# A change to a kernel

A Trainium2 kernel in raw Bass. Each change is traced through the code before it is run; then its result is given, and at the end why.

## The inputs

From the reference program:

~~~python
kernel_name = 'mk_gps_d1_gnn_r8_a39a78'
~~~

The reference program's inputs, by name, type and shape:

~~~text
x: float32 [6250, 256]
src: int32 [100000]
dst: int32 [100000]
L0_gnn_W: float32 [256, 256]
L0_gnn_conv_bias: float32 [256]
L0_gnn_ln_weight: float32 [256]
L0_gnn_ln_bias: float32 [256]
L0_gnn_prelu_a: float32 [1]
L0_mix_t: float32 [4]
L0_mix_w_qkv: float32 [256, 384]
L0_mix_mem_kv: float32 [2, 4, 32, 4]
L0_mix_w_out: float32 [128, 256]
L0_mix_b_out: float32 [256]
L0_mix_g_out: float32 [256]
L0_mix_g_pre: float32 [256]
L0_ffn_gamma: float32 [256]
L0_ffn_beta: float32 [256]
L0_ffn_Wr: float32 [256, 8]
L0_ffn_br: float32 [8]
L0_ffn_W1: float32 [8, 256, 512]
L0_ffn_b1: float32 [8, 512]
L0_ffn_W2: float32 [8, 512, 256]
L0_ffn_b2: float32 [8, 256]
~~~

## The kernel

This version passes the check below. Parts that the changes do not touch are left out, as marked.

~~~python
import concourse.bass as bass
from concourse import mybir
from contextlib import ExitStack
f32, i32, bf16, f16 = mybir.dt.float32, mybir.dt.int32, mybir.dt.bfloat16, mybir.dt.float16
i16 = mybir.dt.int16
ALU, ACT, AX = mybir.AluOpType, mybir.ActivationFunctionType, mybir.AxisListType
P = 128
N, E, D = 6250, 100000, 256
NX, HID, EPS = 8, 512, 1e-5
HEADS, DH, MEM = 4, 32, 4
KC = D // P
HC = HID // P
T = -(-N // P)
TAIL = N - (T - 1) * P
NP = T * P
GC = 4
GE = GC * P
NG = -(-E // GE)
GH = NG // 2
# ... lines 20 to 28 stand in the diff
DWB = (5, 5, 6, 7, 8, 8, 8, 9)
DW = max(DWB)
# ... lines 31 to 35 left out
GQ = NG - ND
FIRST = (1 - GQ) % 4
ZR = 6
WC = 2
NWC = -(-T // WC)
ACCW = N + P
assert ACCW >= (N // WIN + 1) * WIN and ND < GH and NG == 2 * GH and NG == 4 * T and NC % (2 * OHC) == 0 and T % 4 == 1
PADNODE = 8191
SW = -(-N // WIN)
NTILE = (2 * N + NX * (P - 1)) // P
NSTEP = NTILE + 1
assert (NTILE - 1) % 4 == 0
IB = 7
NB = 7
assert 2 * T == 2 * NB * IB
ZS = 16
UN = 4
U = T // UN
W1ROW = KC * HID + HC
PIECE = 250
NPIECE = N // PIECE
SPAN = 2 * PIECE
NSPAN = -(-N // SPAN)
assert NPIECE * PIECE == N
SLAB = 4 * P
NSLAB = -(-T // 4)
NPAIR = -(-T // 2)
def build(nc, a_x, a_src, a_dst, a_gw, a_cb, a_lnw, a_lnb, a_pre, a_wqkv, a_mk, a_mv, a_wout, a_bout,
          a_gout, a_gpre, a_gamma, a_beta, a_wr, a_br, a_w1, a_w2, a_b2, a_out):
    table = nc.dram_tensor("table", (N, D), f32, kind="Internal").ap()
    outside = nc.dram_tensor("outside", (P, NC), f32, kind="Internal").ap()
    ntable = nc.dram_tensor("ntable", (N, D + 2), f32, kind="Internal").ap()
    dflat = nc.dram_tensor("dflat", (NP,), f32, kind="Internal").ap()
    with ExitStack() as ctx:
        def sb(name, shape, dt=f32):
            return ctx.enter_context(nc.sbuf_tensor(name, shape, dt))
        def semaphore(phase, name):
            phase.append(nc.alloc_semaphore(name))
            return phase[-1]
# ... lines 75 to 77 left out
        R1 = sb("R1", [P, T * D])
        R2 = sb("R2", [P, KC * NP])
        R3 = sb("R3", [P, KC * ACCW])
        RG = sb("RG", [P, 4 * W1ROW])
        x_all = R1[:, 0:T * D].rearrange("p (t f) -> p t f", f=D)
        zT = R2[:, :].rearrange("p (k n) -> p k n", k=KC)
# ... lines 84 to 93 left out
        acc = R3[:, :].rearrange("p (k n) -> p k n", k=KC)
        grows = RG[:, 0:16 * D].rearrange("p (s f) -> p s f", f=D)
        dstrel = sb("dstrel", [P, NG + 1, GC])
# ... lines 97 to 102 left out
        srci = sb("srci", [P, NG, GC], i32)
        base_i = sb("base_i", [1, NG], i32)
        off_i = sb("off_i", [1, GC, GH], i32)
        first_i = sb("first_i", [1, GH], i32)
# ... lines 107 to 110 left out
        zrow = sb("zrow", [P, ZR, D])
        vsl = sb("vsl", [P, 2, P + 1])
        flag_i = sb("flag_i", [1, 1], i32)
        ident = sb("ident", [P, P])
        ones = sb("ones", [P, P])
        tri = sb("tri", [P, P])
        iwin = sb("iwin", [P, P])
        valid = sb("valid", [P, 1])
        negbig = sb("negbig", [P, 1])
        wqkv = sb("wqkv", [P, KC, 384])
        gpre = sb("gpre", [P, KC])
        gamma = sb("gamma", [P, KC])
        beta = sb("beta", [P, KC])
        wr = sb("wr", [P, KC, NX])
# ... lines 125 to 133 left out
        deg = sb("deg", [P, T])
        dinv = sb("dinv", [P, T])
        rstd = sb("rstd", [P, T])
        zs_s = sb("zs_s", [P, T])
        zs_b = sb("zs_b", [P, T])
        cq = sb("cq", [P, T])
        x1s = sb("x1s", [P, T])
        x1b = sb("x1b", [P, T])
        ssq = sb("ssq", [P, T])
        sa = sb("sa", [P, T])
        sc = sb("sc", [P, T])
        sd = sb("sd", [P, T])
        slot = sb("slot", [P, 4, D])
# ... lines 147 to 154 left out
        ps = [ctx.enter_context(nc.psum_tensor(f"ps{i}", [P, 512], f32)) for i in range(8)]
        def window(k):
            return ps[k][:, 0:KC * WIN].rearrange("p (h w) -> p h w", h=KC)
        class Chain:
            def __init__(self, eng, s, start=0):
                self.eng, self.s, self.n = eng, s, start
            def done(self, ins):
# ... lines 162 to 188 stand in the diff
        least, cut, bad = (sb(name, [P, GC]) for name in ("least", "cut", "bad"))
        inblk = S_t[:, :, :, :].rearrange("p s c w -> p (s c w)")[:, 500:500 + P]
        isd = sb("isd", [P, 2])
        iokey_i = S_t[:, :, :, :].rearrange("p s c w -> p (s c w)").bitcast(i32)[:, 0:T * DW]
# ... lines 193 to 237 stand in the diff
                                 a_x[lo * P:hi * P, :].rearrange("(t p) f -> p t f", p=P)).then_inc(x_in[k], 16)
                sp.dma_start(x_all[0:TAIL, T - 1, :], a_x[(T - 1) * P:N, :]).then_inc(x_in[6], 16)
                for d_, s_ in (
                    (wqkv[:, :, :], a_wqkv.rearrange("(k p) n -> p k n", p=P)),
                    (gpre[:, :], a_gpre.rearrange("(p k) -> p k", k=KC)),
                    (gamma[:, :], a_gamma.rearrange("(p k) -> p k", k=KC)),
# ... lines 244 to 247 left out
                    (gout[:, :], a_gout.unsqueeze(0).to_broadcast([P, D])),
                    (pre[:, :], a_pre.unsqueeze(0).to_broadcast([P, 1])),
                    (brr[:, :], a_br.unsqueeze(0).to_broadcast([P, NX])),
# ... lines 251 to 281 stand in the diff
                    if t >= UN:
                        act.wait_ge(sum_ok, t - UN + 1)
                    act.activation(slot[:, t % UN, :], x_all[:, t, :], ACT.Copy,
                                   accum_out=total_x[:, t:t + 1]).then_inc(sum_ok, 1)
                def squares(t, u):
                    act.wait_ge(sum_ok, t + (T + 2 - UN))
                    act.activation(slot[:, u, :], x_all[:, bass.ds(t, 1), :].rearrange("p a f -> p (a f)"),
                                   ACT.Square, bias=negmean[:, bass.ds(t, 1)],
                                   accum_out=ssq[:, bass.ds(t, 1)]).then_inc(sum_ok, 1)
                for t in range(T):
                    sums(t)
                act.wait_ge(sum_ok, T)
                act.activation(negmean, total_x, ACT.Copy, scale=-1.0 / D).then_inc(sum_ok, 1)
                act.wait_ge(sum_ok, T + 1)
                with nc.scalar.Fori(0, U) as i:
# ... lines 297 to 325 stand in the diff
                def step(ins):
                    nonlocal n
# ... lines 328 to 459 stand in the diff
                ch.done(nc.vector.tensor_tensor(bad[h, :], bad[h, :], cut[h, :], ALU.add))
                ch.done(nc.vector.scalar_tensor_tensor(cut[h, :], bad[h, :], -1e5, least[h, :], ALU.mult, ALU.add))
# ... lines 462 to 488 stand in the diff
                ch.done(nc.vector.tensor_scalar(slowT[:, ND:NG, :], dstrel[:, ND:NG, :], float(WIN), -1e6, ALU.is_lt,
                                                ALU.mult))
                ch.done(nc.vector.tensor_tensor(slowT, slowT, dT, ALU.add))
# ... lines 492 to 550 stand in the diff
        mrow = slotb[:, 0, 0:P]
# ... lines 552 to 591 left out
        def block_rows(b):
# ... lines 593 to 601 stand in the diff
            key_ok = semaphore(phase, "a_chunk_onehots")
# ... lines 603 to 613 left out
            v_ok = semaphore(phase, "a_values_copied")
# ... lines 615 to 634 left out
            xb_ok = semaphore(phase, "a_x_plus_norm")
# ... lines 636 to 645 left out
            def _(sp):
# ... lines 647 to 659 left out
                for q in range(-2, GQ - 2):
# ... lines 661 to 664 left out
                    if q == B1 + 6:
                        sp.wait_ge(dr_ok, 1)
                        sp.dma_start(dflat.rearrange("(t p) -> t p", p=P), ksl[0:T, 0, :]).then_inc(dr_out, 16)
                sp.wait_ge(dr_out, 16)
                sp.wait_ge(blk_t, NDB - 1)
                sp.dma_start(dall, dflat[0:N].unsqueeze(0).to_broadcast([P, N])).then_inc(da_in, 16)
                sp.wait_ge(pe_done, GQ - 2)
                sp.dma_start(gw, a_gw.rearrange("(k p) n -> p k n", p=P)).then_inc(late, 16)
                for dest, source in ((cbf, a_cb), (lnwf, a_lnw), (lnbf, a_lnb)):
                    sp.dma_start(dest[:, :], source.rearrange("(k p) -> p k", p=P),
                                 allow_slow_non_contiguous=True).then_inc(late, 16)
                sp.wait_ge(late, 16 * 4)
# ... lines 677 to 683 stand in the diff
                        s = 4 * ((q + FIRST) % 4) + c
                        nc.gpsimd.indirect_dma_start(
                            out=grows[:, s, :], out_offset=None, in_=table,
                            in_offset=bass.IndirectOffsetOnAxis(ap=srci[:, ND + q, c:c + 1], axis=0),
                        ).then_inc(got[s], 16)
# ... lines 689 to 752 left out
                def flip(t):
                    pe.wait_ge(q_n, t + 1)
                    if t >= 1:
                        pe.wait_ge(qt_ok, t)
                    nc.tensor.transpose(psT, ksl[:, t % 2, :], ident[:, :]).then_inc(qt_ps, 1)
# ... lines 758 to 885 left out
                def onehots(q):
                    if q >= 2:
                        v.wait_ge(pe_done, q - 1)
                    nc.vector.tensor_tensor(
                        S_t[:, q % 2, :, :], dstrel[:, ND + q, :].unsqueeze(2).to_broadcast([P, GC, WIN]),
                        iwin[:, 0:WIN].unsqueeze(1).to_broadcast([P, GC, WIN]), ALU.is_equal).then_inc(s_ok, 1)
# ... lines 892 to 1097 left out
        phase = []
# ... lines 1099 to 1208 left out
        NR = 4
# ... lines 1210 to 1226 left out
        phase = []
        with nc.Block(no_gpsimd_drain=True) as block:
# ... lines 1229 to 1237 left out
            af_ok = semaphore(phase, "r_affine_slab")
# ... lines 1239 to 1247 left out
            n_ok = semaphore(phase, "r_n_ready")
            keep = [semaphore(phase, f"r_n_kept{k}") for k in range(NR)]
# ... lines 1250 to 1255 left out
            pl = semaphore(phase, "r_pool_order")
# ... lines 1257 to 1261 left out
            inv_ok = semaphore(phase, "r_inverse_psum")
# ... lines 1263 to 1266 left out
            nw_ok = semaphore(phase, "r_row_weights_joined")
            psW = [ps[0], ps[1]]
# ... lines 1269 to 1276 stand in the diff
                def store_x1(h):
                    lo, hi = 4 * h, min(4 * h + 4, T)
                    sp.wait_ge(x_ok, -(-hi // 2))
                    if hi < T:
                        sp.dma_start(a_out[lo * P:hi * P, :].rearrange("(t p) f -> p t f", p=P),
                                     o_all[:, lo:hi, :]).then_inc(x1_out[h // W1H], 16)
                    else:
                        sp.dma_start(a_out[lo * P:N, :], o_all[0:TAIL, lo, :]).then_inc(x1_out[h // W1H], 16)
# ... lines 1285 to 1360 left out
                def flip(p):
                    pe.wait_ge(x_ok, p + 1)
                    if p >= 2:
                        pe.wait_ge(f_ok, p - 1)
                    for u, t in enumerate(pair(p)):
                        for k in range(KC):
                            last = nc.tensor.transpose(psF[p % 2][:, (KC * u + k) * P:(KC * u + k + 1) * P],
                                                       o_all[:, t, k * P:(k + 1) * P], ident[:, :])
                    last.then_inc(f_ps, 1)
# ... lines 1370 to 1677 left out
        phase = expert_phase
        with nc.Block(no_gpsimd_drain=True) as block:
            x_in = [semaphore(phase, f"e_x{k}") for k in range(4)]
# ... lines 1681 to 1709 left out
                def flip(t, s, turn):
                    pe.wait_ge(x_in[s], turn * 16 + 16)
                    pe.wait_ge(u_ok, t + 1)
                    for k in range(KC):
                        last = nc.tensor.transpose(psX[s % 2][:, k * P:(k + 1) * P], xr[:, s, k * P:(k + 1) * P],
                                                   ident[:, :])
                    last.then_inc(xt_ps, 1)
# ... lines 1717 to 1872 left out
~~~

## The check

Each version is built for the chip and then run in the instruction-level simulator with its race detector on. The run must end, and the outputs must be finite and agree with the reference within bounds. A version can fail by a data race, a semaphore race, a deadlock, NaN or inf, wrong values, a read of memory that it has not written, or a refusal by the build. The simulator fills memory that was never written with NaN and refuses most reads of bytes that still belong to an earlier tile.

## Change 1, to the kernel above

~~~diff
--- before.py
+++ after.py
@@ -20,9 +20,11 @@
 WIN = 96
 NC = NG * GC
 OHC = 14
-OHB = NC // OHC
+AHC = 28
+OHB = NC // AHC
 OHR = 4
-assert OHB % OHR == 0
+ECOL = E // P
+assert OHB % OHR == 0 and ECOL < NC and E - ECOL * P <= P
 DBLK = ((0, 27), (27, 38), (38, 46), (46, 53), (53, 59), (59, 65), (65, 70), (70, 75))
 ND = DBLK[-1][1]
 NDB = len(DBLK)
@@ -162,27 +164,28 @@
                 self.n = self.n + 1
                 ins.then_inc(self.s, 1)
                 self.eng.wait_ge(self.s, self.n)
-        dst_ld = R3[:, 0:1024].bitcast(i32).rearrange("p (h e) -> p h e", h=2)
-        src_ld = R3[:, 1024:2048].bitcast(i32).rearrange("p (h e) -> p h e", h=2)
-        dstf = R3[:, 2048:3072].rearrange("p (h e) -> p h e", h=2)
-        relf = R3[:, 3072:4096].rearrange("p (h e) -> p h e", h=2)
-        srcf = R3[:, 4096:5120].rearrange("p (h e) -> p h e", h=2)
-        tmpf = R3[:, 5120:6144].rearrange("p (h e) -> p h e", h=2)
-        dT = R3[:, 6144:6144 + NC].rearrange("p (g c) -> p g c", c=GC)
-        dTi = R3[:, 7000:7000 + NC].bitcast(i32)
-        hiI = R3[:, 7800:7800 + NC].bitcast(i32)
-        loI = R3[:, 8600:8600 + NC].bitcast(i32)
-        hiB = R3[:, 9400:9400 + NC // 2].bitcast(bf16)
-        loB = R3[:, 9800:9800 + NC // 2].bitcast(bf16)
-        iox = RG[:, 0:P * OHC // 2].bitcast(bf16).rearrange("p (j c) -> p j c", c=OHC)
-        ohlo = [R2[:, 1250 * k:1250 * k + P * OHC // 2].bitcast(bf16).rearrange("p (j c) -> p j c", c=OHC)
+        zflat = zrow[:, :, :].rearrange("p s f -> p (s f)")
+        sflat = slot[:, :, :].rearrange("p s f -> p (s f)")
+        dst_ld = zflat[:, 0:1024].bitcast(i32).rearrange("p (h e) -> p h e", h=2)
+        dstf = zflat[:, 0:1024].rearrange("p (h e) -> p h e", h=2)
+        src_ld = R3[:, 0:1024].bitcast(i32).rearrange("p (h e) -> p h e", h=2)
+        srcf = R3[:, 0:1024].rearrange("p (h e) -> p h e", h=2)
+        ends = R3[:, 1024:1024 + NC].bitcast(i32)
+        hiI = R3[:, 2000:2000 + NC].bitcast(i32)
+        loI = R3[:, 3000:3000 + NC].bitcast(i32)
+        hiB = R3[:, 4000:4000 + NC // 2].bitcast(bf16)
+        loB = R3[:, 4500:4500 + NC // 2].bitcast(bf16)
+        relf = RG[:, 0:1024].rearrange("p (h e) -> p h e", h=2)
+        tmpf = sflat[:, 0:1024].rearrange("p (h e) -> p h e", h=2)
+        dT = RG[:, 2048:2048 + NC].rearrange("p (g c) -> p g c", c=GC)
+        slowT = RG[:, 2848:2848 + NC].rearrange("p (g c) -> p g c", c=GC)
+        iox = RG[:, 0:P * AHC // 2].bitcast(bf16).rearrange("p (j c) -> p j c", c=AHC)
+        ohlo = [R2[:, 2500 * k:2500 * k + P * AHC // 2].bitcast(bf16).rearrange("p (j c) -> p j c", c=AHC)
                 for k in range(OHR)]
-        ohhi = [R2[:, 1250 * k + 900:1250 * k + 900 + T * OHC // 2].bitcast(bf16).rearrange("p (j c) -> p j c", c=OHC)
+        ohhi = [R2[:, 2500 * k + 1800:2500 * k + 1800 + T * AHC // 2].bitcast(bf16).rearrange("p (j c) -> p j c", c=AHC)
                 for k in range(OHR)]
-        slowT = R3[:, 10200:10200 + NC].rearrange("p (g c) -> p g c", c=GC)
         zeroB = slotb[:, 0, 0:P // 2].bitcast(bf16)
-        zslot = RG[:, 0:ZS * D].rearrange("p (s f) -> p s f", s=ZS)
-        root3, val3, tmp3 = (RG[:, 3560 + 3 * T * k:3560 + 3 * T * (k + 1)] for k in range(3))
+        root3, val3, tmp3 = (RG[:, 3660 + 3 * T * k:3660 + 3 * T * (k + 1)] for k in range(3))
         negmean, total_x = sd[:, :], sa[:, :]
         iwin_i = slotb[:, 1, 0:P].bitcast(i32)
         cols = sb("cols", [P, 16])
@@ -193,45 +196,76 @@
         FULL = GH * GE
         TWICE = 2 * FULL - E
         assert 0 <= TWICE < GE
+        ZD, ZA = 3, 2
+        ZG = ZD + ZA
+        NZG = -(-(T - 1) // ZG)
+        def dve_tiles(g):
+            return [t for t in range(g * ZG, min(g * ZG + ZG, T)) if t % ZG < ZD]
+        def act_tiles(g):
+            return [t for t in range(g * ZG, min(g * ZG + ZG, T)) if t % ZG >= ZD]
+        def made(tiles, t):
+            return sum(len(tiles(g)) for g in range(t // ZG)) + len([u for u in tiles(t // ZG) if u <= t])
+        def pair(p):
+            return range(2 * p, min(2 * p + 2, T))
+        EARLY = 2
+        POOLED = 6
+        later = []
+        got = [semaphore(later, f"a_rows{k}") for k in range(16)]
         phase = []
         with nc.Block(no_gpsimd_drain=True) as block:
             pads = semaphore(phase, "p_pads")
+            w_end = semaphore(phase, "p_edge_ends_in")
             d_in = semaphore(phase, "p_dst_in")
             e_in = semaphore(phase, "p_src_in")
-            st_sum = semaphore(phase, "p_variance")
-            st_inv = semaphore(phase, "p_stat_inverse")
-            st_ok = semaphore(phase, "p_stats_ready")
             x_in = [semaphore(phase, f"p_x_in{k}") for k in range(7)]
             w_in = semaphore(phase, "p_weights_in")
-            const = semaphore(phase, "p_const")
+            iw_ok = semaphore(phase, "p_iota")
+            id_ok = semaphore(phase, "p_identity")
+            blk_in = semaphore(phase, "p_block_masks")
+            twice = semaphore(phase, "p_doubles_padded")
             dv = semaphore(phase, "p_dve_order")
             pl = semaphore(phase, "p_pool_order")
-            rel_ok = semaphore(phase, "p_rel_ready")
+            iox_ok = semaphore(phase, "p_wide_iota")
+            hi_ok = semaphore(phase, "p_tile_numbers")
+            hb_ok = semaphore(phase, "p_tile_numbers_short")
+            cast_ok = semaphore(phase, "p_edges_cast")
             tr_ok = semaphore(phase, "p_transposed")
             tr_ev = semaphore(phase, "p_transposed_copied")
-            bt_ok = semaphore(phase, "p_base_transposed")
+            rt_ok = semaphore(phase, "p_offsets_transposed")
+            rel_ev = semaphore(phase, "p_offsets_copied")
             least_ok = semaphore(phase, "p_chunk_least")
             first_ok = semaphore(phase, "p_block_first")
+            rel_ok = semaphore(phase, "p_offsets_ready")
+            col_ok = semaphore(phase, "p_bases_ready")
+            bt_ok = semaphore(phase, "p_base_transposed")
             oh_ok = semaphore(phase, "p_onehots_ready")
             oh_free = semaphore(phase, "p_onehots_free")
             deg_ok = semaphore(phase, "p_deg_ready")
             slow_ok = semaphore(phase, "p_outside_ready")
             slow_out = semaphore(phase, "p_outside_stored")
-            root_in = semaphore(phase, "p_root_in")
-            root_ok = semaphore(phase, "p_root_done")
+            sum_ok = semaphore(phase, "p_sums")
+            p_in = semaphore(phase, "p_product_in")
+            p_root = semaphore(phase, "p_product_root")
             aff_ok = semaphore(phase, "p_affine_ready")
-            z_ok = semaphore(phase, "p_z_ready")
-            sum_ok = semaphore(phase, "p_sums")
-            iox_ok = semaphore(phase, "p_wide_iota")
+            val_ok = semaphore(phase, "p_values_ready")
+            root_ok = semaphore(phase, "p_roots_ready")
+            inv_ok = semaphore(phase, "p_inverse_roots")
+            zd_ok = semaphore(phase, "p_z_by_vector")
+            za_ok = semaphore(phase, "p_z_by_scalar")
+            tw = semaphore(phase, "p_table_written")
             zt_ps = semaphore(phase, "p_zT_psum")
             zt_ok = semaphore(phase, "p_zT_copied")
-            tw = [semaphore(phase, f"p_table{k}") for k in range(4)]
+            own_p = semaphore(phase, "p_own_rows_by_pool")
             @block.sync
             def _(sp):
+                sp.dma_start(ends[:, 0:ECOL], a_dst[0:P * ECOL].rearrange("(p e) -> p e", e=ECOL)).then_inc(w_end, 16)
                 for src_, dst_, sem_ in ((a_dst, dst_ld, d_in), (a_src, src_ld, e_in)):
                     for h, at in enumerate((0, E - FULL)):
                         sp.dma_start(dst_[0:GH, h, :], src_[at:at + FULL].rearrange("(p e) -> p e", e=GE)).then_inc(sem_, 16)
-                sp.wait_ge(pads, 1)
+                    if sem_ is d_in:
+                        sp.wait_ge(pads, 1)
+                        sp.dma_start(ends[0:E - P * ECOL, ECOL:ECOL + 1],
+                                     a_dst[P * ECOL:E].rearrange("(p e) -> p e", e=1)).then_inc(w_end, 16)
                 for k in range(7):
                     lo, hi = 7 * k, min(7 * k + 7, T - 1)
                     sp.dma_start(x_all[:, lo:hi, :],
@@ -251,31 +285,39 @@
                     (mk[:, :], a_mk), (mvv[:, :], a_mv),
                 ):
                     sp.dma_start(d_, s_).then_inc(w_in, 16)
+                for g in range(NZG):
+                    lo, hi = g * ZG, min(g * ZG + ZG, T - 1)
+                    sp.wait_ge(zd_ok, made(dve_tiles, hi - 1))
+                    sp.wait_ge(za_ok, made(act_tiles, hi - 1))
+                    sp.dma_start(table[lo * P:hi * P, :].rearrange("(t p) f -> p t f", p=P),
+                                 x_all[:, lo:hi, :]).then_inc(tw, 16)
+                sp.wait_ge(zd_ok, made(dve_tiles, T - 1))
+                sp.wait_ge(za_ok, made(act_tiles, T - 1))
+                sp.dma_start(table[(T - 1) * P:N, :], x_all[0:TAIL, T - 1, :]).then_inc(tw, 16)
                 sp.wait_ge(slow_ok, 1)
                 sp.dma_start(outside, slowT.rearrange("p g c -> p (g c)")).then_inc(slow_out, 16)
-                def write(q, h):
-                    sp.wait_ge(z_ok, q * 4 + 4)
-                    sp.dma_start(table[bass.ds(q * (4 * P), 4 * P), :].rearrange("(t p) f -> p t f", p=P),
-                                 zslot[:, 4 * h:4 * h + 4, :]).then_inc(tw[h], 16)
-                with nc.sync.Fori(0, T // ZS) as i:
-                    for h in range(4):
-                        write(i * 4 + h, h)
-                sp.wait_ge(z_ok, T)
-                sp.dma_start(table[(T - 1) * P:N, :], zslot[0:TAIL, 0, :]).then_inc(tw[0], 16)
-                for h in range(4):
-                    sp.wait_ge(tw[h], 16 * (T // ZS + (1 if h == 0 else 0)))
+                sp.wait_ge(slow_out, 16)
+                sp.wait_ge(tw, 16 * (NZG + 1))
+                sp.wait_ge(w_in, 16 * 12)
             @block.scalar
             def _(act):
-                for n, dest in enumerate((dT, dstrel, srci)):
+                act.wait_ge(iw_ok, 1)
+                act.activation(iox[:, :, :], iwin[:, :].unsqueeze(2).to_broadcast([P, P, AHC]),
+                               ACT.Copy).then_inc(iox_ok, 1)
+                act.wait_ge(hi_ok, 1)
+                act.activation(hiB, hiI, ACT.Copy).then_inc(hb_ok, 1)
+                h = slice(0, GH)
+                act.wait_ge(e_in, 16 * 2)
+                act.activation(srcf[h, :, :], src_ld[h, :, :], ACT.Copy).then_inc(cast_ok, 1)
+                act.wait_ge(twice, 1)
+                act.activation(dstf[h, :, :], dst_ld[h, :, :], ACT.Copy).then_inc(cast_ok, 1)
+                def turned_out(dest, bank, h):
+                    return act.activation(dest[:, h * GH:(h + 1) * GH, :].rearrange("p g c -> p c g"),
+                                          ps[bank][:, 0:GC * GH].rearrange("p (c g) -> p c g", c=GC), ACT.Copy)
+                for n, dest in enumerate((srci, dT)):
                     for h in range(2):
                         act.wait_ge(tr_ok, 2 * n + h + 1)
-                        act.activation(dest[:, h * GH:(h + 1) * GH, :].rearrange("p g c -> p c g"),
-                                       ps[2 * n + h][:, 0:GC * GH].rearrange("p (c g) -> p c g", c=GC),
-                                       ACT.Copy).then_inc(tr_ev, 1)
-                    if n == 0:
-                        act.wait_ge(const, 3)
-                        act.activation(iox[:, :, :], iwin[:, :].unsqueeze(2).to_broadcast([P, P, OHC]),
-                                       ACT.Copy).then_inc(iox_ok, 1)
+                        turned_out(dest, 2 * n + h, h).then_inc(tr_ev, 1)
                 def sums(t):
                     if t % 7 == 0 and t // 7 < 7:
                         act.wait_ge(x_in[t // 7], 16 * (2 if t // 7 == 6 else 1))
@@ -297,29 +339,27 @@
                     for u in range(UN):
                         squares(i * UN + u, u)
                 squares(T - 1, 0)
-                act.wait_ge(root_in, 1)
-                act.activation(root3[:, 0:2 * T], val3[:, 0:2 * T], ACT.Sqrt).then_inc(root_ok, 1)
-                act.wait_ge(root_in, 2)
-                act.activation(root3[:, 2 * T:3 * T], deg[:, :], ACT.Sqrt).then_inc(root_ok, 1)
+                act.wait_ge(p_in, 1)
+                act.activation(zs_s[:, :], zs_b[:, :], ACT.Sqrt).then_inc(p_root, 1)
                 act.wait_ge(aff_ok, 1)
-                def z_tiles(q, h, turn):
-                    if not (isinstance(turn, int) and turn == 0):
-                        act.wait_ge(tw[h], turn * 16)
-                        act.wait_ge(zt_ps, q * 4 - 12)
-                    for u in range(4):
-                        act.activation(zslot[:, 4 * h + u, :],
-                                       x_all[:, bass.ds(q * 4 + u, 1), :].rearrange("p a f -> p (a f)"),
-                                       ACT.Identity, bias=zs_b[:, bass.ds(q * 4 + u, 1)],
-                                       scale=zs_s[:, bass.ds(q * 4 + u, 1)]).then_inc(z_ok, 1)
-                for h in range(4):
-                    z_tiles(h, h, 0)
-                with nc.scalar.Fori(1, T // ZS) as i:
-                    for h in range(4):
-                        z_tiles(i * 4 + h, h, i)
-                act.wait_ge(tw[0], T // ZS * 16)
-                act.wait_ge(zt_ps, T - ZS)
-                act.activation(zslot[:, 0, :], x_all[:, T - 1, :], ACT.Identity, bias=zs_b[:, T - 1:T],
-                               scale=zs_s[:, T - 1:T]).then_inc(z_ok, 1)
+                for g in range(NZG):
+                    for t in act_tiles(g):
+                        act.activation(x_all[:, t, :], x_all[:, t, :], ACT.Identity, bias=zs_b[:, t:t + 1],
+                                       scale=zs_s[:, t:t + 1]).then_inc(za_ok, 1)
+                act.wait_ge(val_ok, 1)
+                act.activation(root3, val3, ACT.Sqrt).then_inc(root_ok, 1)
+                def turned_z(p):
+                    n = len(pair(p)) * P
+                    act.wait_ge(zt_ps, p + 1)
+                    act.activation(zT[:, :, 2 * p * P:2 * p * P + n],
+                                   ps[p % 4][:, 0:KC * n].rearrange("p (k n) -> p k n", k=KC), ACT.Copy).then_inc(zt_ok, 1)
+                for p in range(NPAIR // 2):
+                    turned_z(p)
+                for h in range(2):
+                    act.wait_ge(rt_ok, h + 1)
+                    turned_out(dstrel, 4 + h, h).then_inc(rel_ev, 1)
+                for p in range(NPAIR // 2, NPAIR):
+                    turned_z(p)
             @block.gpsimd
             def _(pool):
                 n = 0
@@ -328,132 +368,179 @@
                     n += 1
                     ins.then_inc(pl, 1)
                     pool.wait_ge(pl, n)
+                step(nc.gpsimd.iota(iwin_i, pattern=[[1, P]], base=0, channel_multiplier=0))
+                step(nc.gpsimd.tensor_copy(iwin[:, :], iwin_i))
+                pool.sem_inc(iw_ok, 1)
                 step(nc.gpsimd.memset(ident[:, :], 0.0))
                 step(nc.gpsimd.affine_select(out=ident[:, :], in_=ident[:, :], compare_op=ALU.not_equal, fill=1.0,
                                              base=0, pattern=[[-1, P]], channel_multiplier=1))
-                pool.sem_inc(const, 1)
+                pool.sem_inc(id_ok, 1)
+                pool.wait_ge(d_in, 16 * 2)
+                nc.gpsimd.memset(dst_ld[0:1, 1, 0:TWICE], PADNODE).then_inc(twice, 1)
                 step(nc.gpsimd.memset(ones[:, :], 1.0))
                 step(nc.gpsimd.memset(inblk, 0.0))
                 for a, b in DBLK:
                     step(nc.gpsimd.tensor_copy(inblk[:, a:b], ident[:, a:a + 1].to_broadcast([P, b - a])))
                 step(nc.gpsimd.affine_select(out=isd[:, 0:1], in_=ones[:, 0:1], compare_op=ALU.is_gt, fill=0.0,
                                              base=ND, pattern=[[0, 1]], channel_multiplier=-1))
-                pool.sem_inc(const, 1)
                 step(nc.gpsimd.memset(isd[:, 1:2], 1.0))
                 for _, g1, d in reversed(RUNS):
                     step(nc.gpsimd.affine_select(out=isd[:, 1:2], in_=isd[:, 1:2], compare_op=ALU.is_ge,
                                                  fill=float(-(-WIN // d)), base=-g1, pattern=[[0, 1]], channel_multiplier=1))
-                step(nc.gpsimd.iota(iwin_i, pattern=[[1, P]], base=0, channel_multiplier=0))
-                step(nc.gpsimd.tensor_copy(iwin[:, :], iwin_i))
-                pool.sem_inc(const, 1)
+                pool.sem_inc(blk_in, 1)
                 step(nc.gpsimd.affine_select(out=tri[:, :], in_=ones[:, :], compare_op=ALU.is_gt, fill=0.0,
                                              base=0, pattern=[[1, P]], channel_multiplier=-1))
                 step(nc.gpsimd.affine_select(out=valid[:, :], in_=ones[:, 0:1], compare_op=ALU.is_gt, fill=0.0,
                                              base=TAIL, pattern=[[0, 1]], channel_multiplier=-1))
                 step(nc.gpsimd.iota(iokey_i, pattern=[[1, T * DW]], base=0, channel_multiplier=0))
                 step(nc.gpsimd.tensor_copy(iokey[:, :], iokey_i))
-                pool.sem_inc(const, 1)
-                var, two = sc[:, :], slice(0, 2 * T)
-                pool.wait_ge(sum_ok, 2 * T + 1)
-                step(nc.gpsimd.tensor_scalar(var, ssq[:, :], 1.0 / D, None, ALU.mult))
-                step(nc.gpsimd.tensor_scalar(val3[:, 0:T], var, EPS, None, ALU.add))
-                pool.sem_inc(st_sum, 1)
-                pool.wait_ge(st_inv, 1)
-                step(nc.gpsimd.tensor_tensor(val3[:, T:2 * T], val3[:, T:2 * T], var, ALU.mult))
-                step(nc.gpsimd.tensor_scalar(val3[:, T:2 * T], val3[:, T:2 * T], float(D), 1e-24, ALU.mult, ALU.max))
-                pool.sem_inc(root_in, 1)
                 pool.wait_ge(w_in, 16 * 12)
                 for k in range(KC):
                     step(nc.gpsimd.tensor_scalar(wqkv[:, k, :], wqkv[:, k, :], gpre[:, k:k + 1], None, ALU.mult))
-                step(nc.gpsimd.tensor_scalar(negbig[:, :], valid[:, :], 1e30, -1e30, ALU.mult, ALU.add))
-                pool.wait_ge(st_inv, 2)
-                step(nc.gpsimd.tensor_tensor(tmp3[:, two], root3[:, two], root3[:, two], ALU.mult))
-                step(nc.gpsimd.tensor_tensor(tmp3[:, two], tmp3[:, two], val3[:, two], ALU.mult))
-                step(nc.gpsimd.tensor_scalar(tmp3[:, two], tmp3[:, two], -0.5, 1.5, ALU.mult, ALU.add))
+                pool.wait_ge(inv_ok, 1)
+                step(nc.gpsimd.tensor_tensor(tmp3, root3, root3, ALU.mult))
+                step(nc.gpsimd.tensor_tensor(tmp3, tmp3, val3, ALU.mult))
+                step(nc.gpsimd.tensor_scalar(tmp3, tmp3, -0.5, 1.5, ALU.mult, ALU.add))
                 step(nc.gpsimd.tensor_tensor(rstd[:, :], root3[:, 0:T], tmp3[:, 0:T], ALU.mult))
+                step(nc.gpsimd.tensor_tensor(cq[:, :], root3[:, T:2 * T], tmp3[:, T:2 * T], ALU.mult))
+                step(nc.gpsimd.tensor_tensor(dinv[:, :], root3[:, 2 * T:3 * T], tmp3[:, 2 * T:3 * T], ALU.mult))
                 step(nc.gpsimd.tensor_tensor(x1b[:, :], negmean, rstd[:, :], ALU.mult))
-                step(nc.gpsimd.tensor_tensor(cq[:, :], root3[:, T:2 * T], tmp3[:, T:2 * T], ALU.mult))
-                pool.sem_inc(st_ok, 1)
                 step(nc.gpsimd.tensor_scalar(x1s[:, :], rstd[:, :], 1.0, None, ALU.add))
+                step(nc.gpsimd.tensor_tensor(sc[:, :], deg[:, :], dinv[:, :], ALU.mult))
                 step(nc.gpsimd.tensor_scalar(cq[:, :], cq[:, :], float(D) ** 0.5, None, ALU.mult))
-                pool.wait_ge(aff_ok, 1)
-                step(nc.gpsimd.tensor_tensor(sc[:, :], deg[:, :], dinv[:, :], ALU.mult))
                 step(nc.gpsimd.tensor_tensor(cq[:, :], cq[:, :], sc[:, :], ALU.mult))
-                pool.wait_ge(slow_out, 16)
-                nc.gpsimd.memset(acc[:, :, N:ACCW], 0.0).then_inc(pl, 1)
-                def own_rows(t):
-                    pool.wait_ge(zt_ok, t + 5)
-                    nc.gpsimd.tensor_copy(acc[:, :, bass.ds(t * P, P)], zT[:, :, bass.ds(t * P, P)]).then_inc(pl, 1)
-                with nc.gpsimd.Fori(0, U) as i:
-                    for u in range(0, UN, 2):
-                        own_rows(i * UN + u)
-                pool.wait_ge(zt_ok, T + 4)
-                nc.gpsimd.tensor_copy(acc[:, :, (T - 1) * P:N], zT[:, :, (T - 1) * P:N]).then_inc(pl, 1)
-                pool.wait_ge(pl, n + 2 + U * UN // 2)
+                step(nc.gpsimd.memset(acc[:, :, N:ACCW], 0.0))
+                for p in range(POOLED):
+                    pool.wait_ge(zt_ok, p + 1)
+                    nc.gpsimd.tensor_copy(acc[:, :, 2 * p * P:(2 * p + 2) * P],
+                                          zT[:, :, 2 * p * P:(2 * p + 2) * P]).then_inc(own_p, 1)
+                pool.wait_ge(tw, 16 * (NZG + 1))
+                pool.wait_ge(tr_ev, 2)
+                pool.wait_ge(rt_ok, 2)
+                for q in range(EARLY):
+                    for c in range(GC):
+                        s = 4 * ((q + FIRST) % 4) + c
+                        nc.gpsimd.indirect_dma_start(
+                            out=grows[:, s, :], out_offset=None, in_=table,
+                            in_offset=bass.IndirectOffsetOnAxis(ap=srci[:, ND + q, c:c + 1], axis=0),
+                        ).then_inc(got[s], 16)
+                pool.wait_ge(own_p, POOLED)
             @block.tensor
             def _(pe):
                 pe.sem_inc(oh_free, OHR)
-                pe.sem_inc(zt_ok, 4)
-                pe.wait_ge(const, 1)
-                for n, arr in enumerate((dstf, relf, srcf)):
-                    if n == 1:
-                        pe.wait_ge(const, 2)
-                        pe.wait_ge(least_ok, 1)
-                        nc.tensor.matmul(ps[6][0:GH, 500:501], inblk[0:GH, 0:GH], least[0:GH, 0:1], start=True,
-                                         stop=True).then_inc(first_ok, 1)
-                    pe.wait_ge(rel_ok, n + 1)
+                pe.wait_ge(id_ok, 1)
+                for n, arr in enumerate((srcf, dstf)):
+                    pe.wait_ge(cast_ok, n + 1)
                     for h in range(2):
                         for c in range(GC):
                             last = nc.tensor.transpose(ps[2 * n + h][:, c * GH:(c + 1) * GH],
                                                        arr[0:GH, h, c * P:(c + 1) * P], ident[0:GH, 0:GH])
                         last.then_inc(tr_ok, 1)
-                pe.wait_ge(rel_ok, 4)
-                for k in range(4):
-                    nc.tensor.transpose(ps[6][0:1, k * GH:(k + 1) * GH], cols[0:GH, k:k + 1], ident[0:GH, 0:GH])
-                pe.wait_ge(tr_ev, 1)
-                for k in range(GC + 1):
-                    last = nc.tensor.transpose(ps[0][0:1, k * GH:(k + 1) * GH], cols[0:GH, 4 + k:5 + k],
-                                               ident[0:GH, 0:GH])
-                last.then_inc(bt_ok, 1)
                 pe.wait_ge(oh_ok, 1)
                 nc.tensor.matmul(ps[7][:, 0:T], zeroB, zeroB[:, 0:T], start=True, stop=False)
                 with nc.tensor.Fori(0, OHB // OHR) as i:
                     for k in range(OHR):
                         pe.wait_ge(oh_ok, i * OHR + (k + 2))
-                        for c in range(OHC):
+                        for c in range(AHC):
                             last = nc.tensor.matmul(ps[7][:, 0:T], ohlo[k][:, :, c], ohhi[k][:, :, c],
                                                     start=False, stop=False)
                         last.then_inc(oh_free, 1)
                 nc.tensor.matmul(ps[7][:, 0:T], zeroB, zeroB[:, 0:T], start=False, stop=True).then_inc(deg_ok, 1)
-                def flip(t, u):
-                    pe.wait_ge(z_ok, t + 1)
-                    pe.wait_ge(zt_ok, t + 1)
-                    for k in range(KC):
-                        last = nc.tensor.transpose(ps[u % 4][:, k * P:(k + 1) * P], zslot[:, u, k * P:(k + 1) * P],
-                                                   ident[:, :])
+                def flip(p):
+                    pe.wait_ge(zd_ok, made(dve_tiles, pair(p)[-1]))
+                    pe.wait_ge(za_ok, made(act_tiles, pair(p)[-1]))
+                    if p >= 4:
+                        pe.wait_ge(zt_ok, p - 3)
+                    n = len(pair(p)) * P
+                    for u, t in enumerate(pair(p)):
+                        for k in range(KC):
+                            last = nc.tensor.transpose(ps[p % 4][:, k * n + u * P:k * n + (u + 1) * P],
+                                                       x_all[:, t, k * P:(k + 1) * P], ident[:, :])
                     last.then_inc(zt_ps, 1)
-                with nc.tensor.Fori(0, T // ZS) as i:
-                    for u in range(ZS):
-                        flip(i * ZS + u, u)
-                flip(T - 1, 0)
+                pe.wait_ge(tr_ev, 4)
+                for p in range(8):
+                    flip(p)
+                pe.wait_ge(blk_in, 1)
+                pe.wait_ge(least_ok, 1)
+                nc.tensor.matmul(ps[6][0:GH, 500:501], inblk[0:GH, 0:GH], least[0:GH, 0:1], start=True,
+                                 stop=True).then_inc(first_ok, 1)
+                for p in range(8, 12):
+                    flip(p)
+                pe.wait_ge(rel_ok, 1)
+                for h in range(2):
+                    for c in range(GC):
+                        last = nc.tensor.transpose(ps[4 + h][:, c * GH:(c + 1) * GH], relf[0:GH, h, c * P:(c + 1) * P],
+                                                   ident[0:GH, 0:GH])
+                    last.then_inc(rt_ok, 1)
+                for p in range(12, 18):
+                    flip(p)
+                pe.wait_ge(col_ok, 1)
+                for k in range(4):
+                    nc.tensor.transpose(ps[6][0:1, k * GH:(k + 1) * GH], cols[0:GH, k:k + 1], ident[0:GH, 0:GH])
+                for k in range(GC + 1):
+                    last = nc.tensor.transpose(ps[7][0:1, k * GH:(k + 1) * GH], cols[0:GH, 4 + k:5 + k],
+                                               ident[0:GH, 0:GH])
+                last.then_inc(bt_ok, 1)
+                for p in range(18, NPAIR):
+                    flip(p)
             @block.vector
             def _(v):
+                nc.vector.memset(ends[:, ECOL:NC], PADNODE).then_inc(pads, 1)
                 nc.vector.memset(x_all[:, T - 1, :], 0.0).then_inc(pads, 1)
                 nc.vector.memset(dstrel[:, NG, :], -1.0)
                 nc.vector.memset(zeroB, 0.0).then_inc(oh_ok, 1)
                 ch = Chain(v, dv)
-                v.wait_ge(d_in, 16 * 2)
                 h = slice(0, GH)
-                ch.done(nc.vector.memset(dst_ld[0:1, 1, 0:TWICE], PADNODE))
-                ch.done(nc.vector.tensor_copy(dstf[h, :, :], dst_ld[h, :, :]))
-                v.sem_inc(rel_ok, 1)
-                ch.done(nc.vector.tensor_reduce(cols[h, 0:2], dstf[h, :, :], AX.X, ALU.min))
+                v.wait_ge(w_end, 16 * 2)
+                ch.done(nc.vector.tensor_scalar(hiI, ends, 7, None, ALU.arith_shift_right))
+                v.sem_inc(hi_ok, 1)
+                ch.done(nc.vector.tensor_scalar(loI, ends, P - 1, None, ALU.bitwise_and))
+                ch.done(nc.vector.tensor_copy(loB, loI))
+                v.wait_ge(hb_ok, 1)
+                v.wait_ge(iox_ok, 1)
+                def onehots(m, k):
+                    v.wait_ge(oh_free, m + 1)
+                    lo = loB[:, bass.ds(m * AHC, AHC)].unsqueeze(1)
+                    hi = hiB[:, bass.ds(m * AHC, AHC)].unsqueeze(1)
+                    nc.vector.tensor_tensor(ohlo[k], lo.to_broadcast([P, P, AHC]), iox, ALU.is_equal)
+                    nc.vector.tensor_tensor(ohhi[k], hi.to_broadcast([P, T, AHC]), iox[:, 0:T, :],
+                                            ALU.is_equal).then_inc(oh_ok, 1)
+                with nc.vector.Fori(0, OHB // OHR) as i:
+                    for k in range(OHR):
+                        onehots(i * OHR + k, k)
+                v.wait_ge(sum_ok, 2 * T + 1)
+                ve, norm = val3[:, 0:T], val3[:, T:2 * T]
+                nc.vector.tensor_scalar(sc[:, :], ssq[:, :], 1.0 / D, None, ALU.mult)
+                ch.done(nc.vector.tensor_scalar(ve, ssq[:, :], 1.0 / D, EPS, ALU.mult, ALU.add))
+                ch.done(nc.vector.reciprocal(norm, ve))
+                ch.done(nc.vector.tensor_tensor(norm, norm, sc[:, :], ALU.mult))
+                ch.done(nc.vector.tensor_scalar(norm, norm, float(D), 1e-24, ALU.mult, ALU.max))
+                v.wait_ge(cast_ok, 2)
                 ch.done(nc.vector.tensor_reduce(least[h, :], dstf[h, 0, :].rearrange("p (c e) -> p c e", c=GC), AX.X,
                                                 ALU.min))
                 v.sem_inc(least_ok, 1)
-                ch.done(nc.vector.tensor_scalar(relf[h, 1, :], dstf[h, 1, :], cols[h, 1:2], None, ALU.subtract))
+                v.wait_ge(deg_ok, 1)
+                prod, inv, fix = zs_b[:, :], zs_s[:, :], sc[:, :]
+                ch.done(nc.vector.scalar_tensor_tensor(prod, ps[7][:, 0:T], 1.0, ve, ALU.add, ALU.mult))
+                v.sem_inc(p_in, 1)
+                nc.vector.tensor_scalar(deg[:, :], ps[7][:, 0:T], 1.0, None, ALU.add)
+                ch.done(nc.vector.tensor_scalar(val3[:, 2 * T:3 * T], ps[7][:, 0:T], 1.0, None, ALU.add))
+                v.sem_inc(val_ok, 1)
+                v.wait_ge(p_root, 1)
+                ch.done(nc.vector.reciprocal(inv, inv))
+                ch.done(nc.vector.tensor_tensor(fix, inv, inv, ALU.mult))
+                ch.done(nc.vector.tensor_tensor(fix, fix, prod, ALU.mult))
+                ch.done(nc.vector.tensor_scalar(fix, fix, -0.5, 1.5, ALU.mult, ALU.add))
+                ch.done(nc.vector.tensor_tensor(inv, inv, fix, ALU.mult))
+                ch.done(nc.vector.tensor_tensor(zs_b[:, :], negmean, zs_s[:, :], ALU.mult))
+                v.sem_inc(aff_ok, 1)
+                for g in range(NZG):
+                    for t in dve_tiles(g):
+                        nc.vector.tensor_scalar(x_all[:, t, :], x_all[:, t, :], zs_s[:, t:t + 1], zs_b[:, t:t + 1],
+                                                ALU.mult, ALU.add).then_inc(zd_ok, 1)
                 v.wait_ge(first_ok, 1)
                 ch.done(nc.vector.tensor_copy(cols[h, 8:9], ps[6][0:GH, 500:501]))
+                ch.done(nc.vector.tensor_reduce(cols[h, 0:2], dstf[h, :, :], AX.X, ALU.min))
                 ch.done(nc.vector.tensor_scalar(cols[h, 4:8], least[h, :], cols[h, 8:9], None, ALU.subtract))
                 ch.done(nc.vector.tensor_scalar(bad[h, :], cols[h, 4:8], 0.0, None, ALU.is_lt))
                 ch.done(nc.vector.tensor_scalar(cut[h, :], cols[h, 4:8], float(DLIM), None, ALU.is_gt))
@@ -462,27 +549,21 @@
                 ch.done(nc.vector.tensor_scalar(cut[h, :], cut[h, :], cols[h, 0:1], isd[h, 0:1], ALU.subtract,
                                                 ALU.mult))
                 ch.done(nc.vector.tensor_scalar(cut[h, :], cut[h, :], cols[h, 0:1], None, ALU.add))
+                nc.vector.tensor_scalar(relf[h, 1, :], dstf[h, 1, :], cols[h, 1:2], None, ALU.subtract)
                 for c in range(GC):
                     last = nc.vector.tensor_scalar(relf[h, 0, c * P:(c + 1) * P], dstf[h, 0, c * P:(c + 1) * P],
                                                    cut[h, c:c + 1], None, ALU.subtract)
                 ch.done(last)
                 v.sem_inc(rel_ok, 1)
-                v.wait_ge(e_in, 16 * 2)
-                ch.done(nc.vector.tensor_copy(srcf[h, :, :], src_ld[h, :, :]))
-                v.sem_inc(rel_ok, 1)
+                v.wait_ge(root_ok, 1)
+                ch.done(nc.vector.reciprocal(root3, root3))
+                v.sem_inc(inv_ok, 1)
                 ch.done(nc.vector.tensor_scalar(tmpf[h, :, :], dstf[h, :, :], float(N), None, ALU.is_lt))
                 ch.done(nc.vector.tensor_tensor(tmpf[h, :, :], tmpf[h, :, :], relf[h, :, :], ALU.mult))
                 ch.done(nc.vector.tensor_reduce(cols[h, 2:4], tmpf[h, :, :], AX.X, ALU.max))
-                v.wait_ge(const, 3)
                 ch.done(nc.vector.tensor_tensor(cols[h, 2:3], cols[h, 2:3], isd[h, 1:2], ALU.mult))
-                v.sem_inc(rel_ok, 1)
-                v.wait_ge(tr_ev, 2)
-                dflat = dT.rearrange("p g c -> p (g c)")
-                ch.done(nc.vector.tensor_copy(dTi, dflat))
-                ch.done(nc.vector.tensor_scalar(hiI, dTi, 7, None, ALU.arith_shift_right))
-                ch.done(nc.vector.tensor_scalar(loI, dTi, P - 1, None, ALU.bitwise_and))
-                ch.done(nc.vector.tensor_copy(hiB, hiI))
-                ch.done(nc.vector.tensor_copy(loB, loI))
+                v.sem_inc(col_ok, 1)
+                v.wait_ge(rel_ev, 2)
                 v.wait_ge(tr_ev, 4)
                 for g0, g1, d in RUNS:
                     nc.vector.tensor_scalar(slowT[:, g0:g1, :], dstrel[:, g0:g1, :], float(d), -1e6, ALU.is_lt, ALU.mult)
@@ -492,59 +573,15 @@
                 v.sem_inc(slow_ok, 1)
                 v.wait_ge(bt_ok, 1)
                 ch.done(nc.vector.tensor_copy(base_i[0:1, :], ps[6][0:1, 0:NG]))
-                ch.done(nc.vector.tensor_scalar(off_i[0:1, :, :].rearrange("p c g -> p (c g)"), ps[0][0:1, 0:GC * GH], 0.0,
+                ch.done(nc.vector.tensor_scalar(off_i[0:1, :, :].rearrange("p c g -> p (c g)"), ps[7][0:1, 0:GC * GH], 0.0,
                                                 float(DLIM), ALU.max, ALU.min))
-                ch.done(nc.vector.tensor_copy(first_i[0:1, :], ps[0][0:1, GC * GH:(GC + 1) * GH]))
+                ch.done(nc.vector.tensor_copy(first_i[0:1, :], ps[7][0:1, GC * GH:(GC + 1) * GH]))
                 ch.done(nc.vector.tensor_reduce(small[0:1, 0:1], ps[6][0:1, NG:2 * NG], AX.X, ALU.max))
                 ch.done(nc.vector.tensor_scalar(flag_i[0:1, :], small[0:1, 0:1], float(WIN), None, ALU.is_ge))
-                v.wait_ge(iox_ok, 1)
-                def onehots(m, k):
-                    v.wait_ge(oh_free, m + 1)
-                    lo = loB[:, bass.ds(m * OHC, OHC)].unsqueeze(1)
-                    hi = hiB[:, bass.ds(m * OHC, OHC)].unsqueeze(1)
-                    nc.vector.tensor_tensor(ohlo[k], lo.to_broadcast([P, P, OHC]), iox, ALU.is_equal)
-                    nc.vector.tensor_tensor(ohhi[k], hi.to_broadcast([P, T, OHC]), iox[:, 0:T, :],
-                                            ALU.is_equal).then_inc(oh_ok, 1)
-                with nc.vector.Fori(0, OHB // OHR - 2) as i:
-                    for k in range(OHR):
-                        onehots(i * OHR + k, k)
-                v.wait_ge(st_sum, 1)
-                ch.done(nc.vector.reciprocal(val3[:, T:2 * T], val3[:, 0:T]))
-                v.sem_inc(st_inv, 1)
-                for k in range(OHR):
-                    onehots(OHB - 2 * OHR + k, k)
-                v.wait_ge(root_ok, 1)
-                ch.done(nc.vector.reciprocal(root3[:, 0:2 * T], root3[:, 0:2 * T]))
-                v.sem_inc(st_inv, 1)
-                for k in range(OHR):
-                    onehots(OHB - OHR + k, k)
-                v.wait_ge(deg_ok, 1)
-                inv, fix = root3[:, 2 * T:3 * T], tmp3[:, 2 * T:3 * T]
-                ch.done(nc.vector.tensor_scalar(deg[:, :], ps[7][:, 0:T], 1.0, None, ALU.add))
-                v.sem_inc(root_in, 1)
-                v.wait_ge(root_ok, 2)
-                ch.done(nc.vector.reciprocal(inv, inv))
-                ch.done(nc.vector.tensor_tensor(fix, inv, inv, ALU.mult))
-                ch.done(nc.vector.tensor_tensor(fix, fix, deg[:, :], ALU.mult))
-                ch.done(nc.vector.tensor_scalar(fix, fix, -0.5, 1.5, ALU.mult, ALU.add))
-                ch.done(nc.vector.tensor_tensor(dinv[:, :], inv, fix, ALU.mult))
-                v.wait_ge(st_ok, 1)
-                ch.done(nc.vector.tensor_tensor(zs_s[:, :], rstd[:, :], dinv[:, :], ALU.mult))
-                ch.done(nc.vector.tensor_tensor(zs_b[:, :], x1b[:, :], dinv[:, :], ALU.mult))
-                v.sem_inc(aff_ok, 1)
-                v.wait_ge(slow_out, 16)
-                def keep(t, u):
-                    v.wait_ge(zt_ps, t + 1)
-                    nc.vector.tensor_copy(zT[:, :, bass.ds(t * P, P)],
-                                          ps[u][:, 0:D].rearrange("p (k n) -> p k n", k=KC)).then_inc(zt_ok, 1)
-                with nc.vector.Fori(0, U) as i:
-                    for u in range(UN):
-                        if u % 2 == 1:
-                            v.wait_ge(zt_ps, i * UN + (u + 1))
-                            nc.vector.tensor_copy(acc[:, :, bass.ds((i * UN + u) * P, P)],
-                                                  ps[u][:, 0:D].rearrange("p (k n) -> p k n", k=KC))
-                        keep(i * UN + u, u)
-                keep(T - 1, 0)
+                for p in range(POOLED, NPAIR):
+                    lo, hi = 2 * p * P, min((2 * p + 2) * P, N)
+                    v.wait_ge(zt_ok, p + 1)
+                    nc.vector.tensor_copy(acc[:, :, lo:hi], zT[:, :, lo:hi])
         over(phase)
         rs = cq
         negM = small[:, 1:2]
@@ -593,9 +630,8 @@
             return adj[b % 2][:, T - KC:T, :]
         def block_of(m):
             return next(b for b, (g0, g1) in enumerate(DBLK) if m < g1 * GC)
-        phase = []
+        phase = later
         with nc.Block(no_gpsimd_drain=True) as block:
-            got = [semaphore(phase, f"a_rows{k}") for k in range(16)]
             pe_done = semaphore(phase, "a_group_multiplied")
             s_ok = semaphore(phase, "a_onehots")
             acc_ok = semaphore(phase, "a_group_added")
@@ -677,7 +713,7 @@
                 sp.wait_ge(da_in, 16)
             @block.gpsimd
             def _(pool):
-                for q in range(GQ):
+                for q in range(EARLY, GQ):
                     if q >= 4:
                         pool.wait_ge(pe_done, q - 3)
                     for c in range(GC):
@@ -1269,8 +1305,6 @@
             psF = [ps[2], ps[3]]
             ident16 = ident[:, :].bitcast(bf16)
             turned = zrow[:, 0:4, :].rearrange("p (s t) f -> p s (t f)", s=2)
-            def pair(p):
-                return range(2 * p, min(2 * p + 2, T))
             psL, psR, psC8, psI = ps[4], ps[5], ps[6], ps[7]
             @block.sync
             def _(sp):
~~~

### Trace

1. Hunks in order.
- Constants: AHC = 28, OHB = 784/28 = 28, ECOL = 781.
- Views: staging moves to zrow, slot, R3[0:4892] and RG. relf = RG[0:1024], iox = RG[0:1792], dT = RG[2048:2832], slowT = RG[2848:3632], root3/val3/tmp3 = RG[3660:4101]. One-hots are in R2 at 2500k.
- Semaphores: `got` moves to `later`. New ones include w_end, hi_ok, hb_ok, cast_ok, rt_ok, col_ok, zd_ok, za_ok and one `tw`.
- Sync: `ends` loads, a moved pads wait, table stores from x_all.
- Scalar: casts, in-place z tiles, zT copies.
- GpSimd: reordered constants, joint root refinement, acc copies, EARLY = 2 gathers into grows.
- Tensor: transposes of srcf, dstf and relf, flips by pair through banks 0-3.
- Vector: two `pads` increments, one-hots first, affine, z tiles, offsets, acc copies.
- Later phase: gathers start at q = 2; `pair` is defined earlier.

2. Constants. N = 6250, T = 49, TAIL = 106, NG = 196, GH = 98, NC = 784. 781*128 = 99968, so 32 edges remain for column 781. The assertions hold: 28 % 4 = 0, 781 < 784, 32 <= 128. RG is 4*(2*512+4) = 4112 words wide and the highest view ends at 4101, so the views fit.

3. Pads. Vector issues
`nc.vector.memset(ends[:, ECOL:NC], PADNODE).then_inc(pads, 1)` and then
`nc.vector.memset(x_all[:, T - 1, :], 0.0).then_inc(pads, 1)`.
The value is 1 after the `ends` memset and 2 after the x_all memset. Sync has one wait, `sp.wait_ge(pads, 1)`, inside the d_in branch. That is right for the DMA into ends[0:32, 781:782]. The former wait in front of the x loads is gone.

4. Does anything else order the tail load after the x_all memset? After the pads wait Sync issues one `ends` load, two a_src loads, seven x loads and then `sp.dma_start(x_all[0:TAIL, T - 1, :], a_x[(T - 1) * P:N, :])`, with no wait among them. pads = 1 shows only that the first memset finished. The second memset writes partitions 0-127 of tile 48 and the DMA writes partitions 0-105 of the same bytes. The Trainium skill's overview says the engines are independent and synchronise only by semaphores, so issue position on another queue orders nothing. These two writes are unordered: a write-write race, in which a late memset could even zero loaded rows. Scalar's `sums(48)` is affected too: its x_in waits cover the DMAs, not the memset of partitions 106-127.

5. Casts. dst_ld and dstf are the same zrow bytes. Pool waits d_in 32 and pads 16 to 32 entries' worth of doubles with `memset(dst_ld[0:1, 1, 0:TWICE])`, TWICE = 98*1024/2*2 - 100000 = 100352 - 100000 = 352 (the earlier phrase about 16 to 32 is wrong; the count is 352). It increments twice, and Scalar waits on it before casting in place. Closed. hiI is gated by hi_ok and hiB by hb_ok.

6. One-hots. Fori(0, 7) with four slots: oh_free starts at 4, trip m = 0 waits 1, m = 4 waits 5, m = 27 waits 28. Tensor waits oh_ok 2 for m = 0 and 29 for m = 27; zeroB supplies the first count. ohhi k = 3 ends at 7500+1800+686 = 9986, inside R2. The counts agree.

7. z and table. NZG = ceil(48/5) = 10. Group 0 has vector tiles 0, 1, 2 and scalar tiles 3, 4. Group 9 has 45, 46, 47 and scalar tile 48. made(dve, 47) = 30 and made(act, 48) = 19. There are 10 + 1 stores, and `tw` is waited at 176 = 16*11, the full total, so sharing that semaphore is harmless. zs_b holds the product until Scalar's Sqrt; Vector rewrites it only after p_root. No fault there.

8. PSUM banks. Banks 0-3 are freed by tr_ev 4 before the flips; flip p >= 4 waits zt_ok p-3. Bank 7 is read by Vector for deg before col_ok, and Tensor reuses it after that. Bank 6's column 500 is read before col_ok as well. Banks 4 and 5 carry only relf here.

9. Can this chain stop? Flips 0-11 are served by Scalar's first 12 copies. Tensor then waits rel_ok, which Vector gives after first_ok (after flip 7) and its z tiles. Scalar waits rt_ok and resumes pair 12, and flip 17 needs zt_ok 14, which follows. val_ok precedes Vector's wait for p_root, so Scalar reaches root_ok. No cycle.

10. Early gathers. GQ = 196-75 = 121 and FIRST = (1-121) % 4 = 0. q = 0 takes slots 0-3, RG[0:1024]; q = 1 takes slots 4-7, RG[1024:2048]. The first range is relf. Who still reads relf? Tensor's transposes are covered by `pool.wait_ge(rt_ok, 2)`. Vector also reads it in `tensor_tensor(tmpf[h, :, :], tmpf[h, :, :], relf[h, :, :], ALU.mult)`, which comes after `v.sem_inc(inv_ok, 1)`.

11. Is that Vector read before the gather? Pool's waits are inv_ok 1 (ahead of the read), zt_ok up to 6, tw 176 (z tiles, earlier), tr_ev 2 and rt_ok 2. All can be met before the read; col_ok, which follows it, is not waited on. Pool's dozen small steps and six copies make the read likely to be first in time, but nothing orders it. A second race, read against DMA write, on partitions 0-97. iox's readers finished before aff_ok and so before tw: no trouble there.

12. acc copies. Pool writes acc pairs 0-5 and columns N on, Vector pairs 6-24, disjoint. They overlie srcf, ends, hiI and hiB in R3. Those readers end before inv_ok for Pool, and before Vector's own later work, so this is closed.

13. Weighing. The pads fault exists on every schedule as an unordered pair and is met at the very start of the phase; the relf read against the gather comes later in the same phase. Neither hangs, and no operand seen is illegal. The values could well come out right in the simulator's timing, but the race detector is expected to report the x_all tail tile, memset against DMA. The forecast is a data race.

Verdict before the run: it fails with a data race (chance of passing: 5 in 100).

### Result

The version failed with a data race.

~~~text
RaceCondition: Single-core race (core 0)
WRITE(R1) without proper synchronization with prior op WRITE(R1) which is DVE instruction #2, but this WRITE is only synchronized with DVE instructions through #1. The current op is SDMA packets on HWDGE queue of SP (qSPDynamicHW) engines 0,1 (#13 on engine 0).
Prior Instruction I-890 : DVE Memset out=[dt.float32@R1_set+12288:[[12544, 128], [1, 256]]] mode=Const constant=0  update:S[p_pads]++1
Current Instruction I-66 :  SP DMACopy out=[dt.float32@R1_set+12288:[[12544, 106], [1, 256]]] in=[dt.float32@in_x_set+1572864:[[256, 106], [1, 256]]] queue=qSPDynamicHW mode=Copy oob_is_err=True cce_op=AluOpType.bypass single_packet=False ant_dge_precooked=True  update:S[p_x_in6]+=16
~~~

## Trying a fix

Steps 3 and 4 found it: prior I-890, DVE #2, is the R1 tail memset; current I-66 is the SP load, ordered through #1 only. It needs `pads` 2. Step 11's relf read needs `col_ok`. Separately, `negbig` lost its printed writer; likely later readers need it.

~~~diff
--- before.py
+++ after.py
@@ -271,4 +271,5 @@
                     sp.dma_start(x_all[:, lo:hi, :],
                                  a_x[lo * P:hi * P, :].rearrange("(t p) f -> p t f", p=P)).then_inc(x_in[k], 16)
+                sp.wait_ge(pads, 2)
                 sp.dma_start(x_all[0:TAIL, T - 1, :], a_x[(T - 1) * P:N, :]).then_inc(x_in[6], 16)
                 for d_, s_ in (
@@ -398,4 +399,5 @@
                 for k in range(KC):
                     step(nc.gpsimd.tensor_scalar(wqkv[:, k, :], wqkv[:, k, :], gpre[:, k:k + 1], None, ALU.mult))
+                step(nc.gpsimd.tensor_scalar(negbig[:, :], valid[:, :], 1e30, -1e30, ALU.mult, ALU.add))
                 pool.wait_ge(inv_ok, 1)
                 step(nc.gpsimd.tensor_tensor(tmp3, root3, root3, ALU.mult))
@@ -418,4 +420,5 @@
                 pool.wait_ge(tr_ev, 2)
                 pool.wait_ge(rt_ok, 2)
+                pool.wait_ge(col_ok, 1)
                 for q in range(EARLY):
                     for c in range(GC):
~~~

Vector reaches both `pads` increments without a wait, so count 2 orders the tail load and, through x_in[6], the Scalar sums. `col_ok` follows the relf read and depends on nothing after Pool's gathers, so no cycle appears. The restored `negbig` step follows its `valid` input. The remaining risk is a hidden fault: x_all now holds z, and left-out readers of it cannot be checked. Chance of passing: 74 in 100.

The patched version passed the check.

The pass confirms that the patched version meets the check; it was not run on a chip. The wait for `pads` 2 cures the reported fault, and the `col_ok` wait closes the separate race of step 11. The `negbig` step was a guess at left-out lines: "likely later readers need it" is unsupported by any printed reader, and no run tested it, or the `col_ok` wait, alone.

## Why change 1 failed

A wait for at least one covers one increment, and the change put another one on `pads`, in front of the x_all memset's in Vector's order. Before the change only the x_all memset incremented `pads`, and `sp.wait_ge(pads, 1)` stood ahead of the x loads, so the pair was ordered. The Trainium skill's overview says that engines synchronise only through semaphores, so a chip is exposed too: a late memset would zero loaded rows, though how often is not known.

The trace in hindsight. Steps 3 and 4 decided it and named the reported pair.

Step 4 is false in "Scalar's `sums(48)` is affected too" as to ordering with partitions 106-127: Scalar earlier does `act.wait_ge(hi_ok, 1)`, which Vector raises after a later instruction, behind the memset in its queue, has completed.

Step 5's "pads 16 to 32 entries' worth" is corrected there to 352, which recounts.

These counts hold: 4112 against 4101, 9986, 30 and 19 tiles, `tw` 176, 121 groups, slots RG[0:1024] and RG[1024:2048], and twelve Pool steps after `inv_ok`. Step 11's race follows from the code and is closed by the `col_ok` wait in the patched version, though no message names it.

To carry over. When a change adds another increment to a semaphore, recheck each wait on it against the instruction that wait must cover. When buffers are moved so that a DMA overwrites them, check for every compute instruction that reads the old bytes that a wait on an increment ordered after its read, or an explicit drain, orders that read before the DMA is issued.
